# Attention step: score matmul grouping, mask addition, and the order of PSUM drains on ScalarE and VectorE

A Trainium2 kernel in raw Bass, reviewed for correctness before it was run.

## The reference

~~~python
import numpy as np
import jax
import jax.numpy as jnp
def _softmax(x, axis=-1):
    return jax.nn.softmax(x, axis=axis)
def _gelu(x):
    return jax.nn.gelu(x, approximate=True)
def _silu(x):
    return jax.nn.silu(x)
def _sigmoid(x):
    return jax.nn.sigmoid(x)
def _layernorm(x, axis=-1, eps=1e-05):
    m = jnp.mean(x, axis=axis, keepdims=True)
    v = jnp.var(x, axis=axis, keepdims=True)
    return (x - m) / jnp.sqrt(v + eps)
def _scatter_add(tgt, idx, src, axis=0):
    return tgt.at[idx].add(src)
def _segment_sum(src, seg, n):
    return jax.ops.segment_sum(src, seg, n)
kernel_name = 'mk_adaln_d1_jaxref_r8_4765b1'
def setup_inputs(seed: int=0):
    np.random.seed(seed)
    _w = jnp.asarray
    def _L0_attn_setup():
        import jax, jax.numpy as jnp
        import numpy as np
        B, S, M = (1, 256, 256)
        H, HKV, D = (32, 8, 64)
        SW = 128
        WAVELENGTH = 150000.0
        SCALE = D ** (-0.25)
        NEG = -1000000000.0
        def _cos_sin(seq_len, dtype):
            half = D // 2
            inv_freq = 1.0 / WAVELENGTH ** (jnp.arange(half, dtype=jnp.float32) * 2.0 / D)
            t = jnp.arange(seq_len, dtype=jnp.float32)
            freqs = t[:, None] * inv_freq[None, :]
            return (jnp.cos(freqs)[None, :, None, :].astype(dtype), jnp.sin(freqs)[None, :, None, :].astype(dtype))
        def _interleaved_rope(x, cos, sin):
            x_even = x[..., ::2]
            x_odd = x[..., 1::2]
            first = x_even * cos - x_odd * sin
            second = x_odd * cos + x_even * sin
            return jnp.stack([first, second], axis=-1).reshape(x.shape)
        key = jax.random.key(seed)
        ks = jax.random.split(key, 8)
        return {'hidden_states': jax.random.normal(ks[0], (B, S, M), jnp.float32), 'Wq': jax.random.normal(ks[1], (M, H, D), jnp.float32) * 0.02, 'bq': jnp.zeros((H, D), jnp.float32), 'Wk': jax.random.normal(ks[2], (M, HKV, D), jnp.float32) * 0.02, 'bk': jnp.zeros((HKV, D), jnp.float32), 'Wv': jax.random.normal(ks[3], (M, HKV, D), jnp.float32) * 0.02, 'bv': jnp.zeros((HKV, D), jnp.float32), 'Wo': jax.random.normal(ks[4], (H, D, M), jnp.float32) * 0.02, 'bo': jnp.zeros((M,), jnp.float32), 'sinks': jax.random.normal(ks[5], (H,), jnp.float32)}
    _L0_attn_in = _L0_attn_setup()
    def _L0_ffn_setup():
        import jax, jax.numpy as jnp
        import numpy as np
        E, K, H, F = (64, 6, 256, 96)
        G, KG = (8, 4)
        SHARED_F = 96
        SCALE = 2.5
        T = 2 * 128
        CAP = 2 * (T * K // E)
        def _grouped_topk(logits, bias):
            scores = jax.nn.sigmoid(logits.astype(jnp.float32))
            scores_b = scores + bias[None, :]
            gs = scores_b.reshape(-1, G, E // G)
            group_scores = jnp.sum(jax.lax.top_k(gs, 2)[0], axis=-1)
            gidx = jax.lax.top_k(group_scores, KG)[1]
            rows = jnp.arange(group_scores.shape[0])[:, None]
            group_mask = jnp.zeros_like(group_scores).at[rows, gidx].set(1.0)
            score_mask = jnp.repeat(group_mask, E // G, axis=-1) > 0
            tmp = jnp.where(score_mask, scores_b, -jnp.inf)
            topk_ids = jax.lax.top_k(tmp, K)[1]
            topk_w = jnp.take_along_axis(scores, topk_ids, axis=-1)
            topk_w = topk_w / jnp.sum(topk_w, axis=-1, keepdims=True)
            return (topk_w * SCALE, topk_ids)
        def _routed_moe(x, topk_w, topk_ids, w_gate, w_up, w_down):
            Tn = x.shape[0]
            flat_e = topk_ids.reshape(-1)
            order = jnp.argsort(flat_e)
            se = flat_e[order]
            pos = jnp.arange(Tn * K) - jnp.searchsorted(se, se, side='left')
            tok = order // K
            valid = pos < CAP
            slot = jnp.where(valid, pos, CAP)
            buf = jnp.zeros((E, CAP + 1, H), x.dtype).at[se, slot].set(x[tok])[:, :CAP]
            h = jax.nn.silu(jnp.einsum('ech,ehf->ecf', buf, w_gate)) * jnp.einsum('ech,ehf->ecf', buf, w_up)
            out = jnp.einsum('ecf,efh->ech', h, w_down)
            gathered = out[se, jnp.minimum(pos, CAP - 1)] * valid.astype(x.dtype)[:, None]
            w = topk_w.reshape(-1)[order].astype(x.dtype)[:, None]
            return jax.ops.segment_sum(gathered * w, tok, num_segments=Tn)
        key = jax.random.key(seed)
        ks = jax.random.split(key, 9)
        s = 0.02
        return dict(hidden_states=jax.random.normal(ks[0], (2, 128, H), jnp.float32), gate_w=jax.random.normal(ks[1], (H, E), jnp.float32) * s, bias=jax.random.normal(ks[2], (E,), jnp.float32) * s, w_gate=jax.random.normal(ks[3], (E, H, F), jnp.float32) * s, w_up=jax.random.normal(ks[4], (E, H, F), jnp.float32) * s, w_down=jax.random.normal(ks[5], (E, F, H), jnp.float32) * s, ws_gate=jax.random.normal(ks[6], (H, SHARED_F), jnp.float32) * s, ws_up=jax.random.normal(ks[7], (H, SHARED_F), jnp.float32) * s, ws_down=jax.random.normal(ks[8], (SHARED_F, H), jnp.float32) * s)
    _L0_ffn_in = _L0_ffn_setup()
    _L0_c = _w((lambda *s: np.random.randn(*s).astype(np.float32) * 0.05)(8, 256))
    _L0_wmod = _w((lambda *s: np.random.randn(*s).astype(np.float32) * 0.05)(256, 6 * 256) * 256 ** (-0.5))
    _d = {'L0_attn_hidden_states': _L0_attn_in['hidden_states'], 'L0_attn_Wq': _L0_attn_in['Wq'], 'L0_attn_bq': _L0_attn_in['bq'], 'L0_attn_Wk': _L0_attn_in['Wk'], 'L0_attn_bk': _L0_attn_in['bk'], 'L0_attn_Wv': _L0_attn_in['Wv'], 'L0_attn_bv': _L0_attn_in['bv'], 'L0_attn_Wo': _L0_attn_in['Wo'], 'L0_attn_bo': _L0_attn_in['bo'], 'L0_attn_sinks': _L0_attn_in['sinks'], 'L0_ffn_gate_w': _L0_ffn_in['gate_w'], 'L0_ffn_bias': _L0_ffn_in['bias'], 'L0_ffn_w_gate': _L0_ffn_in['w_gate'], 'L0_ffn_w_up': _L0_ffn_in['w_up'], 'L0_ffn_w_down': _L0_ffn_in['w_down'], 'L0_ffn_ws_gate': _L0_ffn_in['ws_gate'], 'L0_ffn_ws_up': _L0_ffn_in['ws_up'], 'L0_ffn_ws_down': _L0_ffn_in['ws_down'], 'L0_c': _L0_c, 'L0_wmod': _L0_wmod}
    _x0 = _d['L0_attn_hidden_states']
    _d['L0_attn_hidden_states'] = jax.random.normal(jax.random.fold_in(jax.random.key(seed), 1), (8, 256, 256), dtype=_x0.dtype)
    del _x0
    return _d
def reference(L0_attn_hidden_states, L0_attn_Wq, L0_attn_bq, L0_attn_Wk, L0_attn_bk, L0_attn_Wv, L0_attn_bv, L0_attn_Wo, L0_attn_bo, L0_attn_sinks, L0_ffn_gate_w, L0_ffn_bias, L0_ffn_w_gate, L0_ffn_w_up, L0_ffn_w_down, L0_ffn_ws_gate, L0_ffn_ws_up, L0_ffn_ws_down, L0_c, L0_wmod):
    def _L0_attn_ref(hidden_states, Wq, bq, Wk, bk, Wv, bv, Wo, bo, sinks):
        import jax, jax.numpy as jnp
        import numpy as np
        B, S, M = (1, 256, 256)
        H, HKV, D = (32, 8, 64)
        SW = 128
        WAVELENGTH = 150000.0
        SCALE = D ** (-0.25)
        NEG = -1000000000.0
        def _cos_sin(seq_len, dtype):
            half = D // 2
            inv_freq = 1.0 / WAVELENGTH ** (jnp.arange(half, dtype=jnp.float32) * 2.0 / D)
            t = jnp.arange(seq_len, dtype=jnp.float32)
            freqs = t[:, None] * inv_freq[None, :]
            return (jnp.cos(freqs)[None, :, None, :].astype(dtype), jnp.sin(freqs)[None, :, None, :].astype(dtype))
        def _interleaved_rope(x, cos, sin):
            x_even = x[..., ::2]
            x_odd = x[..., 1::2]
            first = x_even * cos - x_odd * sin
            second = x_odd * cos + x_even * sin
            return jnp.stack([first, second], axis=-1).reshape(x.shape)
        b, s, _ = hidden_states.shape
        groups = H // HKV
        q = jnp.einsum('bqm,muh->bquh', hidden_states, Wq) + bq
        k = jnp.einsum('bkm,mvh->bkvh', hidden_states, Wk) + bk
        v = jnp.einsum('bkm,mvh->bkvh', hidden_states, Wv) + bv
        cos, sin = _cos_sin(s, hidden_states.dtype)
        q = _interleaved_rope(q, cos, sin) * SCALE
        k = _interleaved_rope(k, cos, sin) * SCALE
        k = jnp.repeat(k, groups, axis=2)
        v = jnp.repeat(v, groups, axis=2)
        scores = jnp.einsum('bquh,bkuh->buqk', q, k)
        pos = jnp.arange(s)
        sw_mask = jnp.abs(pos[:, None] - pos[None, :]) <= SW
        scores = jnp.where(sw_mask[None, None, :, :], scores, NEG)
        sink_logits = jnp.broadcast_to(sinks[None, :, None, None], (b, H, s, 1))
        combined = jnp.concatenate([scores, sink_logits], axis=-1)
        probs = jax.nn.softmax(combined.astype(jnp.float32), axis=-1)
        attn = probs[..., :-1].astype(hidden_states.dtype)
        out = jnp.einsum('buqk,bkuh->bquh', attn, v)
        return jnp.einsum('bquh,uhm->bqm', out, Wo) + bo
    def _L0_ffn_ref(hidden_states, gate_w, bias, w_gate, w_up, w_down, ws_gate, ws_up, ws_down):
        import jax, jax.numpy as jnp
        import numpy as np
        E, K, H, F = (64, 6, 256, 96)
        G, KG = (8, 4)
        SHARED_F = 96
        SCALE = 2.5
        T = 2 * 128
        CAP = 2 * (T * K // E)
        def _grouped_topk(logits, bias):
            scores = jax.nn.sigmoid(logits.astype(jnp.float32))
            scores_b = scores + bias[None, :]
            gs = scores_b.reshape(-1, G, E // G)
            group_scores = jnp.sum(jax.lax.top_k(gs, 2)[0], axis=-1)
            gidx = jax.lax.top_k(group_scores, KG)[1]
            rows = jnp.arange(group_scores.shape[0])[:, None]
            group_mask = jnp.zeros_like(group_scores).at[rows, gidx].set(1.0)
            score_mask = jnp.repeat(group_mask, E // G, axis=-1) > 0
            tmp = jnp.where(score_mask, scores_b, -jnp.inf)
            topk_ids = jax.lax.top_k(tmp, K)[1]
            topk_w = jnp.take_along_axis(scores, topk_ids, axis=-1)
            topk_w = topk_w / jnp.sum(topk_w, axis=-1, keepdims=True)
            return (topk_w * SCALE, topk_ids)
        def _routed_moe(x, topk_w, topk_ids, w_gate, w_up, w_down):
            Tn = x.shape[0]
            flat_e = topk_ids.reshape(-1)
            order = jnp.argsort(flat_e)
            se = flat_e[order]
            pos = jnp.arange(Tn * K) - jnp.searchsorted(se, se, side='left')
            tok = order // K
            valid = pos < CAP
            slot = jnp.where(valid, pos, CAP)
            buf = jnp.zeros((E, CAP + 1, H), x.dtype).at[se, slot].set(x[tok])[:, :CAP]
            h = jax.nn.silu(jnp.einsum('ech,ehf->ecf', buf, w_gate)) * jnp.einsum('ech,ehf->ecf', buf, w_up)
            out = jnp.einsum('ecf,efh->ech', h, w_down)
            gathered = out[se, jnp.minimum(pos, CAP - 1)] * valid.astype(x.dtype)[:, None]
            w = topk_w.reshape(-1)[order].astype(x.dtype)[:, None]
            return jax.ops.segment_sum(gathered * w, tok, num_segments=Tn)
        orig_shape = hidden_states.shape
        x = hidden_states.reshape(-1, H)
        router_logits = x @ gate_w
        topk_w, topk_ids = _grouped_topk(router_logits, bias)
        y = _routed_moe(x, topk_w, topk_ids, w_gate, w_up, w_down)
        shared = jax.nn.silu(x @ ws_gate) * (x @ ws_up) @ ws_down
        return (y + shared).reshape(orig_shape)
    x = L0_attn_hidden_states
    mod = (_silu(L0_c) @ L0_wmod).reshape(L0_c.shape[0], 6, 1, -1)
    sa, ca, ga, sb, cb, gb = (mod[:, 0], mod[:, 1], mod[:, 2], mod[:, 3], mod[:, 4], mod[:, 5])
    ga = (2 * (ga >= 0) - 1) * jnp.maximum(jnp.abs(ga), 0.25)
    gb = (2 * (gb >= 0) - 1) * jnp.maximum(jnp.abs(gb), 0.25)
    h = _layernorm(x, axis=-1) * (1 + ca) + sa
    x = x + ga * _L0_attn_ref(h, L0_attn_Wq, L0_attn_bq, L0_attn_Wk, L0_attn_bk, L0_attn_Wv, L0_attn_bv, L0_attn_Wo, L0_attn_bo, L0_attn_sinks)
    h = _layernorm(x, axis=-1) * (1 + cb) + sb
    x = x + gb * _L0_ffn_ref(h, L0_ffn_gate_w, L0_ffn_bias, L0_ffn_w_gate, L0_ffn_w_up, L0_ffn_w_down, L0_ffn_ws_gate, L0_ffn_ws_up, L0_ffn_ws_down)
    return x
_drawn_inputs = setup_inputs
def setup_inputs(seed=0):
    import zlib
    import numpy as np
    out = dict(_drawn_inputs(seed))
    spreads = {'L0_attn_bq': (0.0, 0.8),
     'L0_attn_bk': (0.0, 0.8),
     'L0_attn_bv': (0.0, 0.364),
     'L0_attn_bo': (0.0, 0.331)}
    factors = {'L0_attn_Wq': 8.0,
     'L0_attn_Wk': 8.0,
     'L0_attn_Wv': 8.0,
     'L0_attn_sinks': 8.0,
     'L0_ffn_gate_w': 8.0,
     'L0_ffn_bias': 8.0,
     'L0_ffn_w_gate': 8.0,
     'L0_ffn_w_up': 8.0,
     'L0_ffn_w_down': 8.0,
     'L0_ffn_ws_gate': 8.0,
     'L0_ffn_ws_up': 8.0,
     'L0_ffn_ws_down': 8.0}
    for name, (base, spread) in spreads.items():
        noise = np.random.default_rng([zlib.crc32(name.encode()), seed]).standard_normal(out[name].shape)
        drawn = base * np.exp(spread * noise) if base else spread * noise
        out[name] = jnp.asarray(drawn.astype(out[name].dtype))
    for name, factor in factors.items():
        out[name] = (out[name] * factor).astype(out[name].dtype)
    return out
~~~

## The kernel before

This version passed the check below.

Parts that the change does not touch are left out, as marked.

~~~python
from contextlib import ExitStack
import numpy as np
import concourse.bass as bass
from concourse import mybir
F32, F32R, BF16, U32, I32 = (mybir.dt.float32, mybir.dt.float32r, mybir.dt.bfloat16,
                             mybir.dt.uint32, mybir.dt.int32)
ALU = mybir.AluOpType
ACT = mybir.ActivationFunctionType
AX = mybir.AxisListType
P = 128
B, S, M = 8, 256, 256
H, HKV, D = 32, 8, 64
R = H // HKV
NT = S // P
KM = M // P
QW = R * D
RW = QW + D
GW = RW + D
WINDOW = 128
NEG = -1.0e9
EPS = 1e-5
E, K, F = 64, 6, 96
G, KG = 8, 4
CAP = 2 * (2 * 128 * K // E)
SLOTS = E * CAP
ROUTE_SCALE = 2.5
BIG = 1.0e30
NX = E + 2 * F
SEED = 0x5F3759DF
assert HKV == 8 and NT == 2 and KM == 2 and R == 4
class Tickets:
# ... lines 32 to 54 left out
    def use(self, section, name, b):
        bank, v = self.table[section, name]
        if section == "mid":
            return bank, v + (b - 2) * self.per, v + (b - 2) * self.per - 1
        return bank, v, v - 1 if v > 1 else None
AHEAD = 2
MID_ROUNDS = B - 3
NG_ALL = B * HKV
NORM_AT = 3
MID_AT = {2: "RS", 4: "POS", 5: "SD"}
END_AT = {1: "H2T", 3: "HST"}
FFN_UNITS = ["H2T", "RS", "HST", "POS", "SD"]
def exists(n):
    return not isinstance(n, int) or 0 <= n < NG_ALL
def step_units(n, tag, b):
    ffn = b is not None and b != 0
    names = []
    if exists(n - 2):
        names.append(f"AT{tag}")
    if exists(n - 1):
        names += [f"P{h}{tag}" for h in range(R)]
# ... lines 76 to 83 left out
    if ffn and tag in END_AT:
        names.append(END_AT[tag])
    return names
def round_units(b):
    names = []
    for l in range(HKV):
        names += step_units(NG_ALL // 2 if b == "mid" else b * HKV + AHEAD + l, l, b)
    return names
def build(nc, t):
    xbuf = nc.dram_tensor("expert_rows_in", [SLOTS, M], F32, kind="Internal").ap()
    ybuf = nc.dram_tensor("expert_rows_out", [SLOTS, M], F32, kind="Internal").ap()
    mod_dram = nc.dram_tensor("modulation", [B, 6, M], F32, kind="Internal").ap()
    with ExitStack() as ctx:
        def sb(name, shape, dt=F32, c=ctx):
            return c.enter_context(nc.sbuf_tensor(name, shape, dt))
# ... lines 99 to 102 left out
        w = dict(
            gate=[], up=[], down=[],
            loaded=[ctx.enter_context(nc.semaphore(f"weights_in{i}")) for i in range(RING)])
        for r in range(PREFETCHED):
            place_weights(sb, w, r)
        with ExitStack() as c:
            def sa(name, shape, dt=F32):
                return sb(name, shape, dt, c)
            k = dict(
                x=x, ident=ident, slot_index=slot_index, slot_weight=slot_weight,
# ... lines 113 to 115 left out
                cos=sa("cos", [P, NT, D]), sin=sa("sin", [P, NT, D]),
                ident_r=sa("ident_r", [P, P], F32R), ident_b=sa("ident_b", [P, P], BF16),
                ones_b=sa("ones_b", [P, P], BF16), tri_b=sa("tri_b", [P, P], BF16),
                mask_b=sa("mask_b", [P, NT, P], BF16),
                sink=sa("sink", [P, HKV, R]), neg_sink=sa("neg_sink", [P, HKV, R]),
                w_router=sa("w_router", [P, KM, NX]), w_sdown=sa("w_sdown", [F, M]),
# ... lines 122 to 128 left out
def split(dve_or_pool, hi, lo, full):
    return dve_or_pool.tensor_tensor(lo, full, hi.bitcast(F32), ALU.subtract)
def wait_alone(eng, semaphore, value, met):
    if not isinstance(value, int):
# ... lines 133 to 135 left out
def setup(nc, t, k, xbuf, mod_dram):
    with ExitStack() as c:
        def sb(name, shape, dt=F32):
            return c.enter_context(nc.sbuf_tensor(name, shape, dt))
        def sem(name):
            return c.enter_context(nc.semaphore(name))
# ... lines 142 to 158 left out
        ps_t = c.enter_context(nc.psum_tensor("ps_cond", [P, KM, B], F32))
        ps_m = c.enter_context(nc.psum_tensor("ps_mod", [B, 3, 512], F32))
# ... lines 161 to 166 left out
        N_CONST = 11
# ... lines 168 to 211 left out
        def _(dve):
# ... lines 213 to 256 left out
            nc.vector.tensor_copy(k["ident_r"][:], k["ident"][:]).then_inc(idr_done, 1)
            nc.vector.tensor_copy(k["ident_b"][:], k["ident"][:]).then_inc(idr_done, 1)
            nc.vector.tensor_copy(k["tri_b"][:], tri[:]).then_inc(idr_done, 1)
            nc.vector.tensor_copy(k["mask_b"][:], mask[:]).then_inc(idr_done, 1)
            nc.vector.memset(k["ones_b"][:], 1.0).then_inc(idr_done, 1)
            for g in range(HKV):
                dve.wait_ge(hi_done, g + 1)
                split(nc.vector, k["w_hi"][:, :, g], k["w_lo"][:, :, g], w_raw[:, g]).then_inc(lo_done, 1)
        @block.tensor
        def _(pe):
            pe.wait_ge(small_in, 32)
            pe.wait_ge(cond_step, 3)
            for m in range(KM):
                last = nc.tensor.transpose(ps_t[:, m], cond_s[:, m * P:(m + 1) * P], k["ident"][0:B, 0:B])
            last.then_inc(cond_turned, 1)
            pe.wait_ge(cond_copied, 1)
            pe.wait_ge(mod_in, 16)
            for n in range(3):
                for m in range(KM):
                    last = nc.tensor.matmul(ps_m[:, n], cond_t[:, m], w_mod[:, m, n * 512:(n + 1) * 512],
                                            start=(m == 0), stop=(m == KM - 1))
            last.then_inc(mod_done, 1)
def attention(nc, t, k, w, xbuf, mod_dram):
    x, ident = k["x"], k["ident"]
    tickets = Tickets()
    with ExitStack() as c:
        def sb(name, shape, dt=F32):
            return c.enter_context(nc.sbuf_tensor(name, shape, dt))
        def psum(name, shape):
            return c.enter_context(nc.psum_tensor(name, shape, F32))
        def sem(name):
            return c.enter_context(nc.semaphore(name))
# ... lines 289 to 296 left out
        qk_split = sb("qk_split", [P, 2, NT, 2 * R + 3, D], F32R)
        q_t = sb("q_t", [P, 2, R, S], F32R)
        k_t = sb("k_t", [P, 2, 2, S], F32R)
        row_max = sb("row_max", [P, 2, NT, R])
        neg_max = sb("neg_max", [P, 2, NT, R])
# ... lines 302 to 306 left out
        heads = sb("heads", [P, 2, NT, QW])
        heads_t = sb("heads_t", [P, QW // P, S])
        gate_a = sb("gate_a", [P, 1, M])
        mod_b = sb("mod_b", [P, 3, M])
# ... lines 311 to 347 left out
        tb = [psum(f"tb{i}", [P, 512]) for i in range(2)]
        sc = [psum(f"sc{i}", [P, 2, S]) for i in range(2)]
        po = [psum(f"po{i}", [P, 512]) for i in range(NT)]
        op = psum("op", [P, NT, M])
# ... lines 352 to 381 left out
        def n_par(l, n):
            return (n if l is None else l) % 2
        def group_of(l, n, lag):
            return (n if l is None else AHEAD + l) % HKV + lag & HKV - 1
        def batch_of(l, n, b, lag):
            return (n + lag) // HKV if l is None else b + (AHEAD + l + lag) // HKV
        def await_full(eng, section, name, b):
            bank, v, _ = tickets.use(section, name, b)
            eng.wait_ge(filled[bank], v)
            return bank
        def await_drained(eng, section, name, b):
            bank, v, _ = tickets.use(section, name, b)
# ... lines 394 to 425 left out
        def _(pool):
# ... lines 427 to 476 left out
            def scatter(b, pairs):
                wait_apart(pool, index_done, b + 1)
                for i, j in pairs:
                    nc.gpsimd.indirect_dma_start(
                        xbuf, bass.IndirectOffsetOnAxis(ap=scatter_index[:, i, j:j + 1], axis=0),
                        h2[:, i], None, bounds_check=SLOTS - 1, oob_is_err=False).then_inc(scattered, 16)
            pairs = [(i, j) for i in range(NT) for j in range(K)]
            def step(section, tag, b, n, l):
# ... lines 485 to 525 left out
        def _(act):
            def copy_out(section, name, b, dst, width=512, rows=P):
                bank = await_full(act, section, name, b)
                nc.scalar.activation(dst, tb[bank][0:rows, 0:width], ACT.Copy).then_inc(drained[bank], 1)
            def norm_scale(b):
                if not isinstance(b, int) or b > 0:
# ... lines 532 to 547 left out
            def turn_q(section, names, b, par):
                for i in range(NT):
                    copy_out(section, names[i], b, q_t[:, par, :, i * P:(i + 1) * P])
            def positions_out(section, b, fb):
                bank = await_full(act, section, "POS", b)
                if not isinstance(fb, int) or fb > 0:
                    act.wait_ge(index_done, fb)
                nc.scalar.activation(pos[:].rearrange("p i e -> p (i e)"), tb[bank][:, 0:NT * E], ACT.Copy)\
                    .then_inc(pos_copied, 1)
                act.wait_ge(pos_copied, fb + 1)
                act.sem_inc(drained[bank], 1)
            def exps(n, par, i):
                act.wait_ge(neg_max_done, 2 * n + i + 1)
                for h in range(R):
                    nc.scalar.activation(probs[:, par, i, h], sc[h // 2][:, h % 2], ACT.Exp,
                                         bias=neg_max[:, par, i, h:h + 1]).then_inc(probs_done, 1)
            def exp_sink(n, par):
                act.wait_ge(sink_arg_done, n + 1)
                nc.scalar.activation(sink_exp[:, par], sink_arg[:, par], ACT.Exp).then_inc(sink_exp_done, 1)
            def norm2_scale(b):
                act.wait_ge(norm_step, NORM_STEPS * (b + 1))
                if not isinstance(b, int) or b > 0:
                    act.wait_ge(scattered, 16 * NT * K * b)
                for i in range(NT):
                    nc.scalar.activation(h2[:, i], x[:, bass.ds(b * NT + i, 1)], ACT.Identity,
                                         bias=nmr2[:, i:i + 1], scale=y2[:, i:i + 1]).then_inc(h2_scaled, 1)
            def router_out(section, b, fb):
                bank = await_full(act, section, "RS", b)
                full = tb[bank][:, :].rearrange("p (i n) -> p i n", i=NT)
                nc.scalar.activation(sg[:], full[:, :, 0:E + F], ACT.Exp, scale=-1.0).then_inc(sg_exp, 1)
                nc.scalar.activation(rs[:], full, ACT.Copy).then_inc(rs_copied, 1)
            def turned_probs(section, name, b, h):
                copy_out(section, name, b, probs_t[:, h].rearrange("p i s -> p (i s)"))
            def step(section, tag, b, n, l):
                par = n_par(l, n)
                ffn = l is not None and section != "first"
                nxt = l is not None and section != "last"
                if ffn and l == 1:
                    norm2_scale(b - 1)
                if nxt and l == 2:
                    norm_scale(b + 1)
                if exists(n - 1):
                    turned_probs(section, f"P0{tag}", b, 0)
                if exists(n):
                    exps(n, par, 0)
                if exists(n - 1):
                    turned_probs(section, f"P1{tag}", b, 1)
                if exists(n + 2):
                    qk_high(n + 2, par, 0)
                if exists(n - 1):
                    turned_probs(section, f"P2{tag}", b, 2)
                if exists(n):
                    exps(n, par, 1)
                if exists(n - 1):
                    turned_probs(section, f"P3{tag}", b, 3)
                if exists(n):
                    exp_sink(n, par)
                if exists(n + 2):
                    qk_high(n + 2, par, 1)
                if exists(n + 1):
                    turn_q(section, [f"Q0{tag}", f"Q1{tag}"], b, (par + 1) % 2)
                if ffn and l == 2:
                    router_out(section, b, b - 1)
                if nxt and l == NORM_AT:
                    ht_high(section, "H", b, b + 1)
                if ffn and l == 4:
                    positions_out(section, b, b - 1)
                if exists(n + 1):
                    copy_out(section, f"KT{tag}", b, k_t[:, (par + 1) % 2])
                if ffn and l == 1:
                    copy_out(section, f"H2T", b, h2_t[:].rearrange("p k s -> p (k s)"))
                if ffn and l == 3:
                    copy_out(section, "HST", b, hs_t[:], S, F)
            def start():
                act.wait_ge(preset, 1)
                norm_scale(0)
                ht_high("start", "H", 0, 0)
                for n in range(2):
                    for i in range(NT):
                        qk_high(n, n, i)
                turn_q("start", ["Q0", "Q1"], 0, 0)
                copy_out("start", "KT", 0, k_t[:, 0])
            def end():
                norm2_scale(B - 1)
                copy_out("end", "H2T", 0, h2_t[:].rearrange("p k s -> p (k s)"))
                router_out("end", 0, B - 1)
                copy_out("end", "HST", 0, hs_t[:], S, F)
                positions_out("end", 0, B - 1)
            rounds(act, step, start, end)
        @block.vector
        def _(dve):
            def copy_out(section, name, b, dst, width=512):
                bank = await_full(dve, section, name, b)
                nc.vector.tensor_copy(dst, tb[bank][:, 0:width]).then_inc(drained[bank], 1)
            def ht_low(section, name, b, nb):
                bank, v_, _ = tickets.use(section, name, b)
                dve.wait_ge(ht_hi_done, nb + 1)
                split(nc.vector, ht_hi[:].rearrange("p k s -> p (k s)"), ht_lo[:].rearrange("p k s -> p (k s)"),
                      tb[bank][:, :]).then_inc(ht_ready, 1)
                dve.wait_ge(ht_ready, nb + 1)
                dve.sem_inc(drained[bank], 1)
            def add_bias(n, g, quad, i):
# ... lines 650 to 656 left out
            def rope_sin(n, i):
# ... lines 658 to 663 left out
                nc.vector.tensor_tensor(b2, q2, sn, ALU.mult).then_inc(sin_done, 1)
            def row_maxima(n, par, i, pair):
                dve.wait_ge(scores_done, 2 * (2 * n + i) + pair + 1)
                nc.vector.tensor_reduce(row_max[:, par, i, 2 * pair:2 * pair + 2], sc[pair][:], AX.X, ALU.max)\
                    .then_inc(row_max_done, 1)
            def negate_maxima(n, g, par, i):
# ... lines 670 to 738 left out
            def each(a):
                return a[:].rearrange("p i (g e) -> p i g e", g=G)
            def route_bests(fb):
                pick(fb, nc.vector.tensor_tensor(sbias[:], sg[:, :, 0:E], k["r_bias"][:].unsqueeze(1).to_broadcast((P, NT, E)), ALU.add))
# ... lines 743 to 792 left out
                if not isinstance(fb, int) or fb > 0:
                    dve.wait_ge(x_done, fb)
                nc.vector.tensor_tensor(shared[:], tb[bank][:, :].rearrange("p (i m) -> p i m", i=NT),
                                        mod_b[:, 2:3].to_broadcast((P, NT, M)), ALU.mult).then_inc(shared_gated, 1)
                dve.wait_ge(shared_gated, fb + 1)
                dve.sem_inc(drained[bank], 1)
            def ffn_part(section, b, l, at):
                fb = b - 1
                if (l, at) == (0, 0):
                    norm2_stats(fb)
                    norm2_guess(fb)
                    norm2_newton(fb)
                if (l, at) == (0, 1):
                    norm2_newton(fb)
                if (l, at) == (0, 2):
                    norm2_newton(fb)
                    norm2_shift(fb)
                if (l, at) == (2, 1):
                    sigmoid_scores(fb)
                    release_rs(section, b, fb)
                if (l, at) == (2, 2):
                    sigmoid_gate(fb)
                if (l, at) == (3, 0):
                    route_bests(fb)
                    route_groups(fb)
                if (l, at) == (4, 0):
                    route_candidates(fb)
                    route_experts(fb)
                if (l, at) == (4, 1):
                    route_weights(fb)
                if (l, at) == (5, 0):
                    route_slots(fb)
                    route_index(fb)
                if (l, at) == (5, 1):
                    shared_out(section, b, fb)
                if (l, at) == (6, 0):
                    for i in two:
                        route_match(fb, i)
                if (l, at) == (6, 1):
                    route_pairs(fb)
            def step(section, tag, b, n, l):
                par = n_par(l, n)
                ffn = l is not None and section != "first"
                if exists(n + 2):
                    add_bias(n + 2, group_of(l, n, 2), group_of(l, n, 2) % 4, 0)
                if exists(n):
                    row_maxima(n, par, 0, 0)
                    row_maxima(n, par, 0, 1)
                    negate_maxima(n, group_of(l, n, 0), par, 0)
                if exists(n - 2):
                    copy_out(section, f"AT{tag}", b, heads_t[:].rearrange("p k s -> p (k s)"))
                if exists(n + 2):
                    rope_sin(n + 2, 0)
                    add_bias(n + 2, group_of(l, n, 2), group_of(l, n, 2) % 4, 1)
                if exists(n):
                    row_maxima(n, par, 1, 0)
                if exists(n + 2):
                    rope_sin(n + 2, 1)
                if exists(n):
                    row_maxima(n, par, 1, 1)
                    negate_maxima(n, group_of(l, n, 0), par, 1)
                    sink_exponents(n, group_of(l, n, 0), par)
                if l == 7:
                    attention_out(b)
                if ffn:
                    ffn_part(section, b, l, 0)
                if exists(n - 1):
                    normalise(n - 1, 1 - par, 0)
                if l == NORM_AT and section != "last":
                    ht_low(section, "H", b, b + 1)
                if ffn:
                    ffn_part(section, b, l, 1)
                if exists(n - 1):
                    normalise(n - 1, 1 - par, 1)
                if ffn:
                    ffn_part(section, b, l, 2)
            def start():
                nc.vector.memset(v[:, :, :, D:D + 1], 1.0)
                nc.vector.memset(taken[:], 0.0)
                nc.vector.memset(gscore[:, :, G:], -BIG).then_inc(preset, 1)
                ht_low("start", "H", 0, 0)
                for n in range(2):
                    for i in range(NT):
                        add_bias(n, n, n, i)
                        rope_sin(n, i)
            def end():
                fb = B - 1
                norm2_stats(fb)
                norm2_guess(fb)
                for _ in range(3):
                    norm2_newton(fb)
                norm2_shift(fb)
                sigmoid_scores(fb)
                release_rs("end", 0, fb)
                sigmoid_gate(fb)
                route_bests(fb)
                route_groups(fb)
                route_candidates(fb)
# ... lines 891 to 898 left out
            rounds(dve, step, start, end)
        @block.tensor
        def _(pe):
            def claim(section, name, b):
                bank, _, before = tickets.use(section, name, b)
                if before is not None:
                    pe.wait_ge(drained[bank], before)
                return bank
            def turn_norm(section, name, b, nb):
                pe.wait_ge(h_ready, 2 * nb + 2)
                bank = claim(section, name, b)
                for m in range(KM):
                    for i in range(NT):
                        last = nc.tensor.transpose(tb[bank][:, m * S + i * P:m * S + (i + 1) * P],
                                                   h_norm[:, i, m * P:(m + 1) * P], ident[:])
                last.then_inc(filled[bank], 1)
            def project(nb, n, g, i):
                pe.wait_ge(ht_ready, nb + 1)
                if not (isinstance(n, int) and n == 0 and i == 0):
                    pe.wait_ge(proj_read, 2 * n + i)
                    pe.wait_ge(v_read, 2 * n + i)
                rows = slice(i * P, (i + 1) * P)
                terms = [(a, w, m) for m in range(KM) for a, w in
                         ((ht_hi, k["w_hi"]), (ht_hi, k["w_lo"]), (ht_lo, k["w_hi"]))]
                for j, (a, w, m) in enumerate(terms):
                    last = nc.tensor.matmul(pj[:, 0:GW], a[:, m, rows], w[:, m, g],
                                            start=(j == 0), stop=(j == len(terms) - 1))
                last.then_inc(proj_done, 1)
            def turn_q(section, name, b, n, par, i):
                pe.wait_ge(qk_lo_done, 2 * n + i + 1)
                bank = claim(section, name, b)
                for h in range(R):
                    last = nc.tensor.matmul(tb[bank][:, h * P:(h + 1) * P],
                                            qk_split[:, par, i, 2 * h:2 * h + 2].rearrange("p e d -> p (e d)"),
                                            k["ident_r"][:], start=True, stop=True)
                last.then_inc(filled[bank], 1)
            def turn_k(section, name, b, n, par):
                pe.wait_ge(key_again_done, n + 1)
                bank = claim(section, name, b)
                for e in range(2):
                    for i in range(NT):
                        pair = qk_split[:, par, i, 2 * R + e:2 * R + e + 2].rearrange("p e d -> p (e d)")
                        last = nc.tensor.matmul(tb[bank][:, e * S + i * P:e * S + (i + 1) * P], pair,
                                                k["ident_r"][:], start=True, stop=True)
                last.then_inc(filled[bank], 1)
            def scores(n, par, i, pair):
                if not (isinstance(n, int) and n == 0 and i == 0):
                    pe.wait_ge(probs_done, R * (2 * n + i - 1) + 2 * pair + 2)
                rows = slice(i * P, (i + 1) * P)
                far = slice((1 - i) * P, (2 - i) * P)
                for e in range(2):
                    q, out = q_t[:, par, 2 * pair + e, rows], sc[pair][:, e]
                    nc.tensor.matmul(out, q, k_t[:, par, 0], start=True, stop=False)
                    nc.tensor.matmul(out[:, far], k["ident_b"][:], k["mask_b"][:, i], start=False, stop=False)
                    last = nc.tensor.matmul(out, q, k_t[:, par, 1], start=False, stop=True)
                last.then_inc(scores_done, 1)
            def turn_probs(section, name, b, n, par, h):
                if h == 0:
                    pe.wait_ge(probs_done, 2 * R * (n + 1))
                bank = claim(section, name, b)
                for j in range(NT):
                    for i in range(NT):
                        last = nc.tensor.transpose(tb[bank][:, j * S + i * P:j * S + (i + 1) * P],
                                                   probs[:, par, i, h, j * P:(j + 1) * P], ident[:])
                last.then_inc(filled[bank], 1)
            def values(section, names, b, n, quad, i):
                if i == 0:
                    for name in names[2:]:
                        await_drained(pe, section, name, b)
                if not (isinstance(n, int) and n == 0):
                    pe.wait_ge(heads_done, 2 * n + i - 1)
                for h in range(R):
                    for j in range(NT):
                        last = nc.tensor.matmul(po[i][:, h * (D + 1):(h + 1) * (D + 1)],
                                                probs_t[:, h, j, i * P:(i + 1) * P], v[:, quad, j],
                                                start=(j == 0), stop=(j == NT - 1))
                last.then_inc(pv_done, 1)
            def turn_heads(section, name, b, n, par):
                pe.wait_ge(heads_done, 2 * n + 2)
                bank = claim(section, name, b)
                for m in range(QW // P):
                    for i in range(NT):
                        last = nc.tensor.transpose(tb[bank][:, m * S + i * P:m * S + (i + 1) * P],
                                                   heads[:, par, i, m * P:(m + 1) * P], ident[:])
                last.then_inc(filled[bank], 1)
            def project_out(section, name, b, n, g, nb):
                await_drained(pe, section, name, b)
                if g == 0 and not (isinstance(nb, int) and nb == 0):
                    pe.wait_ge(attn_read, nb)
                for i in range(NT):
                    for m in range(QW // P):
                        last = nc.tensor.matmul(op[:, i], heads_t[:, m, i * P:(i + 1) * P],
                                                k["wo"][:, g * (QW // P) + m],
                                                start=(g == 0 and i == 0 and m == 0),
                                                stop=(g == HKV - 1 and m == QW // P - 1), skip_group_check=True)
                last.then_inc(op_done, 1)
            def turn_norm2(section, b, fb):
                pe.wait_ge(h2_done, fb + 1)
                bank = claim(section, "H2T", b)
                for m in range(KM):
                    for i in range(NT):
                        last = nc.tensor.transpose(tb[bank][:, m * S + i * P:m * S + (i + 1) * P],
                                                   h2[:, i, m * P:(m + 1) * P], ident[:])
                last.then_inc(filled[bank], 1)
            def router(section, b):
                await_drained(pe, section, "H2T", b)
                bank = claim(section, "RS", b)
                for i in range(NT):
                    for m in range(KM):
                        last = nc.tensor.matmul(tb[bank][:, i * NX:(i + 1) * NX], h2_t[:, m, i * P:(i + 1) * P],
                                                k["w_router"][:, m], start=(m == 0), stop=(m == KM - 1))
                last.then_inc(filled[bank], 1)
            def turn_shared(section, b, fb):
                pe.wait_ge(hs_step, 2 * fb + 2)
                bank = claim(section, "HST", b)
                for i in range(NT):
                    last = nc.tensor.transpose(tb[bank][0:F, i * P:(i + 1) * P], hs[:, i], ident[:])
                last.then_inc(filled[bank], 1)
            def positions(section, b, fb):
                pe.wait_ge(sel_done, fb + 1)
                bank = claim(section, "POS", b)
                for i in range(NT):
                    out = tb[bank][:, i * E:(i + 1) * E]
                    nc.tensor.matmul(out, k["tri_b"][:], sel[:, i], start=True, stop=False)
                    last = nc.tensor.matmul(out, k["ones_b"][:], taken[:], start=False, stop=(i == 0))
                    if i == 1:
                        last = nc.tensor.matmul(out, k["ones_b"][:], sel[:, 0], start=False, stop=True)
                last.then_inc(filled[bank], 1)
            def shared_down(section, b):
                await_drained(pe, section, "HST", b)
                bank = claim(section, "SD", b)
                for i in range(NT):
                    last = nc.tensor.matmul(tb[bank][:, i * M:(i + 1) * M], hs_t[:, i * P:(i + 1) * P],
                                            k["w_sdown"][:], start=True, stop=True)
                last.then_inc(filled[bank], 1)
            def step(section, tag, b, n, l):
# ... lines 1035 to 1044 left out
                if exists(n - 2):
                    turn_heads(section, f"AT{tag}", b, n - 2, par)
                if exists(n):
                    scores(n, par, 0, 1)
# ... lines 1049 to 1058 left out
                if exists(n - 2):
                    project_out(section, f"AT{tag}", b, n - 2, group_of(l, n, -2), batch_of(l, n, b, -2))
                if exists(n + 1):
                    turn_q(section, f"Q0{tag}", b, n + 1, 1 - par, 0)
# ... lines 1063 to 1103 left out
NORM_STEPS = 2 * NT + 3 + 3 * 3 + 1
ROUTE_STEPS = (1 + NT * G) + (1 + NT + 1 + NT) + (1 + 2 + 1) + (NT + 1 + NT + 1 + 1) + 4 \
    + (3 + 3 + NT) + (1 + 1 + 2) + 2 * NT + 1
CHUNK = 4
CS = CHUNK * CAP
RING = 4
NCHUNK = E // CHUNK
HALF = CS // 2
WEIGHT_LOADS = 3
PREFETCHED = 1
# ... lines 1114 to 1122 left out
def experts(nc, t, w, x, ident, slot_index, slot_weight, xbuf, ybuf, mod_dram):
    with ExitStack() as c:
        def sb(name, shape, dt=F32):
            return c.enter_context(nc.sbuf_tensor(name, shape, dt))
        def sem(name):
            return c.enter_context(nc.semaphore(name))
        for r in range(PREFETCHED, RING):
            place_weights(sb, w, r)
        rows = sb("rows", [HALF, RING, 2, M])
        rows_t = sb("rows_t", [P, 2, KM, CS])
        ex = sb("ex", [F, 2, CS])
# ... lines 1134 to 1148 left out
        pt = [c.enter_context(nc.psum_tensor(f"pt{i}", [P, 512], F32)) for i in range(2)]
        pg = [c.enter_context(nc.psum_tensor(f"pg{i}", [P, 512], F32)) for i in range(2)]
        pd = [c.enter_context(nc.psum_tensor(f"pd{i}", [P, 512], F32)) for i in range(4)]
# ... lines 1152 to 1170 left out
        def exists(a):
            return not isinstance(a, int) or a < NCHUNK
        def is_first(a, n):
            return isinstance(a, int) and a < n
        @block.sync
        def _(sp):
            def load_rows(a, r):
                sp.dma_start(rows[:, r], x_rows[:, bass.ds(a, 1)]).then_inc(rows_in[r], 16)
            def refill(a, r):
                if exists(a + RING):
# ... lines 1181 to 1195 left out
            for par in range(2):
                sp.wait_ge(written[par], 16 * B // 2)
        @block.tensor
        def _(pe):
            pe.wait_ge(flagged, 2)
            nc.tensor.matmul(pd[3][0:1, 0:B * NT * K], ones[:], has_slot[:].rearrange("p n k -> p (n k)"),
                             start=True, stop=True).then_inc(counted, 1)
            def turn_rows(a, r):
                pe.wait_ge(rows_in[r], 16 * (a // RING + 1) if isinstance(a, int) else 16 * ((a - r) // RING + 1))
                if not is_first(a, 2):
                    pe.wait_ge(turned_out, a - 1)
                for m in range(KM):
                    for h in range(2):
                        src = rows[:, r, h].rearrange("s (p k) -> s k p", k=KM)[:, m]
                        last = nc.tensor.transpose(pt[r % 2][:, m * CS + h * HALF:m * CS + (h + 1) * HALF],
                                                   src, ident[0:HALF, 0:HALF])
                last.then_inc(turned, 1)
            def gate_up(a, r):
# ... lines 1214 to 1219 left out
                for u, wu in enumerate((w["gate"], w["up"])):
                    for e in range(CHUNK):
                        for m in range(KM):
                            last = nc.tensor.matmul(
                                pg[par][0:F, u * CS + e * CAP:u * CS + (e + 1) * CAP],
                                wu[r][:, e, m * F:(m + 1) * F], rows_t[:, par, m, e * CAP:(e + 1) * CAP],
                                start=(m == 0), stop=(m == KM - 1))
                last.then_inc(hidden_done, 1)
            def down(a, r):
# ... lines 1229 to 1235 left out
                for e in range(CHUNK):
                    last = nc.tensor.matmul(pd[2 * par + e // 2][0:CAP, (e % 2) * M:(e % 2 + 1) * M],
                                            hid[:, par, e * CAP:(e + 1) * CAP], w["down"][r][:, e], start=True, stop=True)
                    if e % 2:
                        last.then_inc(down_done, 1)
# ... lines 1241 to 1250 left out
        def stores_before(a, r):
            return 16 * (a // 2) if isinstance(a, int) else 16 * ((a - r) // 2 + r // 2)
        @block.scalar
        def _(act):
# ... lines 1255 to 1288 left out
        def _(dve):
# ... lines 1290 to 1332 left out
            STEPS = 1 + NT * K + 1
# ... lines 1334 to 1362 left out
        def _(pool):
# ... lines 1364 to 1367 left out
            def gather_rows(par, n, j):
                nc.gpsimd.indirect_dma_start(
                    gathered[:, par, n, j], None, ybuf,
                    bass.IndirectOffsetOnAxis(ap=index[:, par, n, j:j + 1], axis=0),
                    bounds_check=SLOTS - 1, oob_is_err=False).then_inc(gathered_in[par], 16)
            def gather(b, par, i):
                if not isinstance(i, int):
# ... lines 1375 to 1388 left out
def constants():
# ... lines 1390 to 1396 left out
    mask = np.stack([np.where(P + j - i > WINDOW, NEG, 0.0), np.where(P + i - j > WINDOW, NEG, 0.0)], 1)
    return {
        "cos": tiles(np.concatenate([cos, cos], 1)), "sin": tiles(np.concatenate([-sin, sin], 1)),
        "ident": np.eye(P, dtype=np.float32), "tri": (i < j).astype(np.float32), "mask": mask.astype(np.float32),
        "slot_base": (np.arange(E) * CAP + 1).astype(np.float32)[None, :],
    }
def kernel(**inputs):
# ... lines 1404 to 1422 left out
    }
    nc = bacc.Bacc("TRN2", target_bir_lowering=False, num_devices=1)
    feed, t = {}, {}
    for name, value in arrays.items():
        value = np.ascontiguousarray(value)
        feed[f"in_{name}"] = value
        t[name] = nc.dram_tensor(f"in_{name}", value.shape, mybir.dt.from_np(value.dtype), kind="ExternalInput").ap()
    t["out"] = nc.dram_tensor("out", [B * S, M], F32, kind="ExternalOutput").ap()
    build(nc, t)
    got = run_bass_kernel_spmd(nc, [feed], core_ids=[0])
    return got.results[0]["out"].reshape(B, S, M)
~~~

## The change

The change shortens the per-group attention step. For each pair of heads the scores now issue both first products, then one bf16 identity matmul that adds the window mask to both heads through a broadcast operand, then both second products, so four mask matmuls per step replace eight. ScalarE copies out the last transposed probability block before it starts the second row tile's exponentials. VectorE copies the transposed heads between the two row-maximum reductions, so TensorE gets its banks back sooner.

~~~diff
--- before.py
+++ after.py
@@ -595,12 +595,12 @@
                 if exists(n + 2):
                     qk_high(n + 2, par, 0)
                 if exists(n - 1):
                     turned_probs(section, f"P2{tag}", b, 2)
+                if exists(n - 1):
+                    turned_probs(section, f"P3{tag}", b, 3)
                 if exists(n):
                     exps(n, par, 1)
-                if exists(n - 1):
-                    turned_probs(section, f"P3{tag}", b, 3)
                 if exists(n):
                     exp_sink(n, par)
                 if exists(n + 2):
                     qk_high(n + 2, par, 1)
@@ -836,12 +836,13 @@
                 if exists(n + 2):
                     add_bias(n + 2, group_of(l, n, 2), group_of(l, n, 2) % 4, 0)
                 if exists(n):
                     row_maxima(n, par, 0, 0)
+                if exists(n - 2):
+                    copy_out(section, f"AT{tag}", b, heads_t[:].rearrange("p k s -> p (k s)"))
+                if exists(n):
                     row_maxima(n, par, 0, 1)
                     negate_maxima(n, group_of(l, n, 0), par, 0)
-                if exists(n - 2):
-                    copy_out(section, f"AT{tag}", b, heads_t[:].rearrange("p k s -> p (k s)"))
                 if exists(n + 2):
                     rope_sin(n + 2, 0)
                     add_bias(n + 2, group_of(l, n, 2), group_of(l, n, 2) % 4, 1)
                 if exists(n):
@@ -945,13 +946,18 @@
                 if not (isinstance(n, int) and n == 0 and i == 0):
                     pe.wait_ge(probs_done, R * (2 * n + i - 1) + 2 * pair + 2)
                 rows = slice(i * P, (i + 1) * P)
                 far = slice((1 - i) * P, (2 - i) * P)
+                def product(e, part):
+                    return nc.tensor.matmul(sc[pair][:, e], q_t[:, par, 2 * pair + e, rows], k_t[:, par, part],
+                                            start=(part == 0), stop=(part == 1), skip_group_check=True)
                 for e in range(2):
-                    q, out = q_t[:, par, 2 * pair + e, rows], sc[pair][:, e]
-                    nc.tensor.matmul(out, q, k_t[:, par, 0], start=True, stop=False)
-                    nc.tensor.matmul(out[:, far], k["ident_b"][:], k["mask_b"][:, i], start=False, stop=False)
-                    last = nc.tensor.matmul(out, q, k_t[:, par, 1], start=False, stop=True)
+                    product(e, 0)
+                nc.tensor.matmul(sc[pair][:, :, far], k["ident_b"][:],
+                                 k["mask_b"][:, i:i + 1].to_broadcast((P, 2, P)),
+                                 start=False, stop=False, skip_group_check=True)
+                for e in range(2):
+                    last = product(e, 1)
                 last.then_inc(scores_done, 1)
             def turn_probs(section, name, b, n, par, h):
                 if h == 0:
                     pe.wait_ge(probs_done, 2 * R * (n + 1))
~~~

## The check

The check is the build for the chip, then a run in the instruction-level simulator with its race detector on. The run must end, and the outputs must be finite and agree with the reference within bounds. The ways it can end:

A. it passes
B. a data race: two accesses to the same memory (SBUF, PSUM or DRAM) that nothing orders, a PSUM bank conflict among them
C. a semaphore race: a wait that different increments can meet, or an increment or clear that is not ordered with a wait and can change what the wait sees
D. deadlock or hang: instructions wait on each other for ever, whether the build finds the cycle, the simulator stops, or the run times out
E. NaN or inf turns up in an output or on the way
F. wrong values: finite, but they differ from the reference by more than the check allows
G. a read of memory that was never written or still holds another tile's data, or an access out of bounds
H. the build refuses the kernel: no space, an operand or instruction that the hardware rules do not allow, or a check of the builder such as low-precision accumulation
I. the chip stops the program with an error

## The review, before the run

**PSUM accumulation state in `scores`.** `sc[pair]` is `psum(f"sc{i}", [P, 2, S])` in F32. Per partition that is 2 × 256 × 4 = 2048 bytes, exactly one bank, so heads e=0 and e=1 of a pair share a bank on all four quadrants. The old loop finished all three matmuls of e=0 before e=1 issued its `start=True`. The new code opens both groups first, because `product` has `start=(part == 0)` and runs for e=0 and e=1 before anything accumulates.

The Trainium skill's PSUM page says a first matmul clears the written bits, though not the data, over the whole 2 KiB bank on every quadrant it writes. It also says a later matmul without that flag overwrites wherever the bit is clear.

Trace for i=0, where `far` is columns 128..255 of each head:

- `product(0, 0)` writes columns 0..255; bits 0..255 are set.
- `product(1, 0)` clears all 512 bits, writes 256..511, and sets only 256..511.
- The mask matmul finds 128..255 clear, so it overwrites the first product of e=0 with the mask. On 384..511 it adds correctly.
- `product(0, 1)` finds 0..127 clear and overwrites. On 128..255 it adds to the bare mask.
- `product(1, 1)` finds its bits set and adds correctly.

Head e=1 is right. Head e=0 ends as `q·k_t[:, par, 1]` plus mask, with the `k_t[:, par, 0]` term lost. For i=1 the two column halves swap roles.

**Size of the loss.** `turn_k` uses overlapping slot pairs and q is laid out as (hi, lo). Part 0 therefore appears to hold hi·hi + lo·lo, and part 1 the small cross terms. Losing part 0 leaves even heads with scores near zero, plus the mask. Their softmax is almost uniform apart from the sink. The inputs scale Wq and Wk by 8, so true scores have a spread of several units. Sixteen of 32 heads are wrong, the error reaches the output through a gate of at least 0.25, and it can also change expert routing.

**Does the simulator model a bank-wide clear?** `project_out` starts only at `g == 0 and i == 0 and m == 0`, while `op` is `[P, NT, M]`, one bank. Its i=1 half depends on the i=0 start clearing the whole bank in each of eight batches. That version passed, so bank-wide clearing is modelled. `skip_group_check=True` removes the objection to interleaved groups and changes no bits.

**Finite?** Every column of `sc` is written. The mask is −1e9 and `neg_max` is added, so no inf or NaN is expected.

**Semaphores in `scores`.** The wait `R * (2 * n + i - 1) + 2 * pair + 2` still precedes all writes and covers the previous exponentials of both heads. There is still one `scores_done` increment per call. Safe.

**Mask operand.** `mask_b[:, i:i + 1].to_broadcast((P, 2, P))` matches the `[P, 2, 128]` output. It has 256 columns inside one bank, and both operands are bf16. Safe.

**ScalarE reorder.** P3 is now copied before `exps(n, par, 1)`. In the same step nothing on TensorE up to P3's transpose appears to need those exponentials: `scores(n, par, 1, …)` needs `exps(n, par, 0)`, and `turn_probs` reads the `1 - par` half. `values` waits for P2 and P3 to drain, so P3 must be turned before it. No cycle found, though part of TensorE's `step` is not shown.

**VectorE reorder.** TensorE issues `turn_heads` before `scores(n, par, 0, 1)`, so copying AT before `row_maxima(n, par, 0, 1)` follows issue order. The `heads_done` count it needs comes from the previous step. Overwriting `heads_t` is ordered by `await_full`, whose transposes follow the previous `project_out` in TensorE order. Safe.

**Counts.** Both moves keep the number and per-bank order of `drained` increments, provided nothing else drains between the swapped points.

Least trusted place: the second `start=True` in `product`, issued while the first head's group is still open in the same bank.

Chances: A 4%, B 1%, C 1%, D 2%, E 1%, F 88%, G 1%, H 2%, I 0%.

Forecast: F

## The result

The version gave wrong values.

~~~text
output 0 (8, 256, 256): relative error 4.693e-01 (under 2e-2 is asked for); farthest at (0, 161, 104): -1.2348318099975586 for 6.632800579071045
~~~

## The repair

A later version passed the same check. Against the failing version:

~~~diff
--- before.py
+++ after.py
@@ -943,19 +943,19 @@
                                                 k["ident_r"][:], start=True, stop=True)
                 last.then_inc(filled[bank], 1)
             def scores(n, par, i, pair):
                 if not (isinstance(n, int) and n == 0 and i == 0):
                     pe.wait_ge(probs_done, R * (2 * n + i - 1) + 2 * pair + 2)
                 rows = slice(i * P, (i + 1) * P)
                 far = slice((1 - i) * P, (2 - i) * P)
                 def product(e, part):
                     return nc.tensor.matmul(sc[pair][:, e], q_t[:, par, 2 * pair + e, rows], k_t[:, par, part],
-                                            start=(part == 0), stop=(part == 1), skip_group_check=True)
+                                            start=(part == 0 and e == 0), stop=(part == 1), skip_group_check=True)
                 for e in range(2):
                     product(e, 0)
                 nc.tensor.matmul(sc[pair][:, :, far], k["ident_b"][:],
                                  k["mask_b"][:, i:i + 1].to_broadcast((P, 2, P)),
                                  start=False, stop=False, skip_group_check=True)
                 for e in range(2):
                     last = product(e, 1)
                 last.then_inc(scores_done, 1)
             def turn_probs(section, name, b, n, par, h):
~~~

## Why

The fault is the start flag in `product`: `start=(part == 0)`, called by `for e in range(2): product(e, 0)` before any second product. `sc[pair]` is `[P, 2, S]` in F32, which is 2 × 256 × 4 = 2048 bytes per partition, or one PSUM bank holding both heads. The second starting matmul is therefore issued into a bank where the first head's sum is still open.

The Trainium skill's PSUM page states the rule. A starting matmul clears the written bits of the whole bank on the quadrants it writes, while the data stay. A later matmul without the flag adds where the bit is set and overwrites where it is clear.

For `i` = 0, `far` is columns 128..255 of each head:

1. `product(0, 0)` writes columns 0..255 and sets their bits.
2. `product(1, 0)` clears all 512 bits, writes 256..511 and sets only those.
3. The mask matmul finds 128..255 clear, so the mask replaces head 0's first product there. On 384..511 it adds.
4. `product(0, 1)` finds 0..127 clear and overwrites them. It adds to the bare mask on 128..255.
5. `product(1, 1)` finds set bits and adds.

Head e=1 is right, and head e=0 has lost its whole `k_t[:, par, 0]` term. For `i` = 1 the two halves change places, with the same loss. That affects heads 0 and 2 of each group of four, so 16 of 32.

All columns are written, so the result is finite and nothing is left unwritten. The even heads get wrong softmax weights. This fits the reported relative error of 4.693e-01 against 2e-2.

The old loop had a start for each head too, but it was harmless. It finished all three matmuls of e=0 before e=1 started, and the clear touched bits of a finished sum, whose data remained.

The repair changes one expression, to `start=(part == 0 and e == 0)`. `product(0, 0)` still clears the bank on every call, so no bits survive from the previous use. `product(1, 0)` then finds 256..511 clear, so it overwrites stale scores and sets those bits without disturbing 0..255. The mask and both second products add everywhere. This cures the cause and does not silence a check.

The repair leaves several things as they were: the broadcast mask operand, `skip_group_check=True` on all five matmuls, the earlier P3 copy on ScalarE and the earlier AT copy on VectorE. The passing version has all of them, so none is at fault. `skip_group_check=True` presumably kept the group check from refusing the interleaved groups; the interleaved order without it was not run.

The evidence does not settle how the error divides between the even heads directly and any change in expert routing that follows. The lines that fill the three key slots of `qk_split` are left out, so it is an inference that part 0 holds the large hi·hi term. The size of the error agrees with it, since losing only small cross terms would be expected to do far less.

## On a chip

It would do harm on a chip: the even heads would silently lose their first product and the outputs would be wrong with no error raised. This rests on the Trainium skill's PSUM page, which reports this overwrite as measured on trn2 with two groups open in one bank and quadrant; this kernel was not run on a chip.

## The review in hindsight

The review found the fault and chose the right letter. The deciding step was to compute that `[P, 2, S]` in F32 is exactly one bank, and then to follow the written bits column by column through the five matmuls in their new order.

A second step closed the remaining doubt, which was whether the simulator clears bits bank-wide. `project_out` starts only at `g == 0 and i == 0 and m == 0`, yet its `i` = 1 half must also be reset for each batch, and that version passed. The same lines show the form that the repair took: one start per bank, with later groups overwriting where the bits are clear.

The review marked the hi/lo content of the two parts as apparent only, which the printed lines justify. Its estimate that the loss would be large agreed with the result. It also found no cycle in the ScalarE move, with part of TensorE's `step` not shown, and called the VectorE move safe; the later passing version keeps both.

## What to carry to other kernels

When matmuls are regrouped so that several accumulation groups are open together, compute each output's bytes and see which groups share a PSUM bank and quadrant. While one group there is still accumulating, a start flag on another clears its bits. Where a single start serves several groups on disjoint columns, check that it is issued first, that its clear covers every quadrant the later groups write, and that no matmul has set the bits of their columns since. A start per group that did no harm while each group finished before the next one started can do harm once the groups are interleaved, so the flag must be rechecked whenever the issue order changes. Treat `skip_group_check=True` added in such a change as a reason to trace the written bits by hand.
